# A change to a kernel

A Trainium2 kernel in Tile. Each change is traced through the code before it is run; then its result is given, and at the end why.

## The kernel

This version passes the check below. Parts that the changes do not touch are left out, as marked.

~~~python
from contextlib import ExitStack
import concourse.bass as bass
import concourse.tile as tile
from concourse import mybir
from concourse.bass import ds
from concourse.masks import make_identity
from concourse._compat import with_exitstack
F32 = mybir.dt.float32
I32 = mybir.dt.int32
BF16 = mybir.dt.bfloat16
FP16 = mybir.dt.float16
F32R = mybir.dt.float32r
AF = mybir.ActivationFunctionType
ALU = mybir.AluOpType
AX = mybir.AxisListType
ENG = mybir.EngineType
P = 128
D = 64
L = 3
T = 4
CH = T * P
# ... lines 22 to 25 left out
W = 32
BITS = 5
FAR = 2.0**100
GS = 4
LB = 4
FB = 4
BW = 4
SL = 16
WINDOWS = 22
SLOTS = WINDOWS * SL
BINS = 25
KEYED = 12
PART = SLOTS - 2 * P
# ... lines 39 to 44 stand in the diff
PAIRS = (P // (2 * SL), WINDOWS // 2, WINDOWS // 2)
LEAD = 8
REACH = (392, 416, 456, CH)
def slot(j):
    return j % 2 * (LB // 2) + j // 2
@with_exitstack
def general_path(
    ctx: ExitStack,
    tc: tile.TileContext,
# ... lines 54 to 69 left out
):
    nc = tc.nc
    N = out.shape[0]
    NB = x.shape[0] // P
    NC = dst.shape[0]
    GS = 4
    groups = [(g, min(GS, NB - g)) for g in range(0, NB, GS)]
    J = -(-NC * NB // P)
    const = ctx.enter_context(tc.tile_pool(name="const", bufs=1))
    dram = ctx.enter_context(tc.tile_pool(name="dram", bufs=1, space=bass.MemoryType.DRAM))
    state = ctx.enter_context(tc.tile_pool(name="state", bufs=1))
    psum = ctx.enter_context(tc.tile_pool(name="psum", bufs=2, space=bass.MemoryType.PSUM))
    def ps(tag):
        return psum.tile([P, 512], F32, tag=tag, name=f"ps_{tag}")
    ident = const.tile([P, P], F32, name="ident")
    make_identity(nc, ident)
    wcat = const.tile([D, L, 3 * D], F32, name="wcat")
    bcat = const.tile([P, L, 3 * D], F32, name="bcat")
    for i, (w, b) in enumerate(((Wv, bv), (Wk, bk), (Ws, bs))):
# ... lines 89 to 101 left out
    pw = ps("a")
    for i in range(L):
        nc.vector.tensor_copy(ev[:D, i, :], ident[:D, :D])
        nc.vector.tensor_copy(eq[:, i, :D], ident[:D, :D])
        nc.tensor.transpose(pw[:D, i * D : (i + 1) * D], we[:, i, :], ident[:D, :D])
# ... lines 107 to 112 left out
    src_sb = const.tile([P, NC * T], I32, name="src_sb")
# ... lines 114 to 122 left out
    with tc.tile_pool(name="plan", bufs=1) as plan:
        NK = -(-NC // P)
        rows = plan.tile([P, NK, CH], I32, name="rows")
        first = plan.tile([P, NK], F32, name="first")
        last = plan.tile([P, NK], F32, name="last")
# ... lines 128 to 135 left out
        base = plan.tile([P, NB], F32, name="base")
        nc.gpsimd.iota(base, pattern=[[P, NB]], base=0, channel_multiplier=0, allow_small_or_imprecise_dtypes=True)
        chunk = plan.tile([P, NK], F32, name="chunk")
        nc.gpsimd.iota(chunk, pattern=[[P, NK]], base=0, channel_multiplier=1, allow_small_or_imprecise_dtypes=True)
# ... lines 140 to 158 left out
        ones = plan.tile([NB, P], F32, name="ones")
# ... lines 160 to 173 left out
        shift = plan.tile([P, NB], F32, name="shift")
# ... lines 175 to 180 left out
        nc.gpsimd.iota(pair, pattern=[[1, J]], base=0, channel_multiplier=J, allow_small_or_imprecise_dtypes=True)
# ... lines 182 to 185 left out
        for b in range(NB - 1):
            past = plan.tile([P, J], F32, tag="past", bufs=2, name="past")
# ... lines 188 to 190 left out
        both = plan.tile([P, J, 2], I32, name="both")
# ... lines 192 to 213 left out
        nc.scalar.activation(var, var, AF.Sqrt, bias=eps, scale=1.0 / D)
# ... lines 215 to 219 left out
    for layer in range(L):
        table = dram.tile([NB * P, 2 * D], F32, name=f"table{layer}")
        with tc.tile_pool(name=f"node{layer}", bufs=2) as work:
            for g, n in groups:
# ... lines 224 to 236 left out
                for j in range(0, n, 2):
# ... lines 238 to 243 left out
                    bias = bcat[:, layer : layer + 1, :].to_broadcast([P, m, 3 * D])
# ... lines 245 to 254 left out
        with tc.tile_pool(name=f"ahead{layer}", bufs=1) as ahead, tc.tile_pool(name=f"edge{layer}", bufs=2) as work:
# ... lines 256 to 277 left out
            def attend(pipe, iv, loaded):
                feat, to, _ = loaded
# ... lines 280 to 334 left out
        with tc.tile_pool(name=f"post{layer}", bufs=2) as work:
# ... lines 336 to 365 left out
    with tc.tile_pool(name="end", bufs=1) as work:
# ... lines 367 to 404 left out
):
    nc = tc.nc
    N = out.shape[0]
    NB = x.shape[0] // P
    NC = dst.shape[0]
    NK = -(-NC // P)
# ... lines 411 to 425 left out
    const = ctx.enter_context(tc.tile_pool(name="const", bufs=1))
    dram = ctx.enter_context(tc.tile_pool(name="dram", bufs=1, space=bass.MemoryType.DRAM))
# ... lines 428 to 435 left out
    small = ctx.enter_context(tc.tile_pool(name="small", bufs=3))
    gates = ctx.enter_context(tc.tile_pool(name="gates", bufs=8 * LB))
    nodes = ctx.enter_context(tc.tile_pool(name="nodes", bufs=2))
    first_layer = ctx.enter_context(ExitStack())
    sorts = first_layer.enter_context(tc.tile_pool(name="sorts", bufs=2))
    def ps(tag):
        return psum.tile([P, 512], F32, tag=tag, name=f"ps_{tag}", bufs={"a": 2, "x": 2}.get(tag, 1))
    NT = NC // LB
    U0 = LEAD
    assert 2 * (WINDOWS - 1) + BW < NB <= 2 * BINS and NT % TURN == 0 and U0 % TURN == 0 and REST * LB == P
    EARLY = -(-(2 * (2 * PAIRS[0] - 1) + BW) // GS) * GS
# ... lines 447 to 449 left out
    def placed(layer, k):
        return k < NT and (layer > 0 or k >= U0)
    eaS = dram.tile([NC, D, CH], F32, name="eaS")
    eaP = dram.tile([NT, P, LB * T * D], F32, name="eaP")
    toS = dram.tile([NT, P, CH], BF16, name="toS")
    keyS = dram.tile([KEYED, NT // TURN + 1, TURN, LB, 2 * SL], FP16, name="keyS")
    xts = [x] + [dram.tile([NB * P, D], F32, name=f"x{i}") for i in range(1, L)]
    HEAD = U0 * LB * T
    src_a = const.tile([P, HEAD], I32, name="src_a")
    nc.sync.dma_start(src_a, src[:, :HEAD])
    src_b = const.tile([P, NC * T], I32, name="src_b")
    loaded, spares = {}, {}
    def fetch(layer, k):
        c0, m = batches[k]
# ... lines 464 to 470 left out
        if not placed(layer, k):
            nc.sync.dma_start(
                feat[:, :m, :, 1].rearrange("p c t d -> p (c t) d"),
                ea[c0 : c0 + m].rearrange("c (t p) d -> p (c t) d", p=P),
            )
        loaded[layer, k] = feat
        if layer and placed(layer, k):
            spares[layer, k] = later.tile([P, D], F32, name="few", bufs=FB + 1)
# ... lines 479 to 485 left out
    def indices(layer, k, c, t):
        if not placed(layer, k):
            return (src_a if not layer and k < U0 else src_b), k * LB * T + c * T + t
        return src_b, k * LB * T + (LB - 1 if c is None else t * LB + c)
# ... lines 490 to 500 left out
    def settle(layer, k):
        if layer and placed(layer, k):
            for c in range(LB):
                nc.scalar.copy(
# ... lines 505 to 507 left out
    def await_turn(layer, k):
        those = rows_wanted(layer, k)
        pending.extend((layer, k, c, t, k * LB + i * LB / len(those)) for i, (c, t) in enumerate(those))
    def release(layer, upto, copy=nc.vector.tensor_copy):
        while pending and pending[0][0] == layer and pending[0][4] < upto - 0.01:
            layer, k, c, t, _ = pending.pop(0)
            index, i = indices(layer, k, c, t)
            gate = gates.tile([P, 1], I32, name="gate")
            copy(gate, index[:, i : i + 1])
            take(layer, k, c, t, gate)
    ident = const.tile([P, P], F32, name="ident")
# ... lines 519 to 532 stand in the diff
        nc.sync.dma_start(rows[k][:n, :], dst[k * P : k * P + n, :])
        if not k:
            nc.scalar.dma_start(src_b, src)
    spare_rows = rows_now[:D, NB - 3 * L :, :]
    ke = spare_rows[:, : 2 * L].rearrange("p (h l) d -> p h l d", h=2)
    nc.scalar.dma_start(ke[:, 0], Wk.rearrange("l i o -> i l o"))
    nc.scalar.dma_start(ke[:, 1], We.rearrange("l i o -> i l o"))
    wq = spare_rows[:, 2 * L :]
# ... lines 541 to 563 left out
    spans = dram.tile([NK * P, 2], F32, name="spans")
    places = dram.tile([NC, BITS + 1, CH], BF16, name="places")
    base = const.tile([1, len(batches)], I32, name="base")
    spare_row = nodes.tile([P, 2, GS, R], F32, name="both", bufs=1).rearrange("p h j c -> p (h j c)")
    assert 5 * NC <= 4 * GS * R and NC <= GS * P
    ends = spare_row[0:1, : 2 * NC].rearrange("o (c two) -> o c two", two=2)
# ... lines 570 to 573 left out
    qq = dram.tile([P, (NB + 1) * P + BACK], F32, name="qq")
    sk = state.tile([P, NB, D + 1], F32, name="sk")
    eps = const.tile([P, 1], F32, name="eps")
    def locate(k, m):
        half = CH // 2
        for i in range(2):
            at = slice(k * CH + i * half, k * CH + (i + 1) * half)
            room = nodes.tile([P, 2, GS, P], F32, name="w", bufs=1).rearrange("p h j c -> p (h j c)")
# ... lines 582 to 605 stand in the diff
        nc.vector.tensor_copy(
            code[slot(j) * W : (slot(j) + 1) * W, j * W : j * W + BITS + 1],
            bit[slot(j) * W : (slot(j) + 1) * W, :],
        )
    pc = ps("a")
    nc.tensor.transpose(pc[:, :P], code, ident)
    codeT = const.tile([P, P], BF16, name="codeT")
    nc.vector.tensor_scalar(codeT, pc[:, :P], FAR, None, ALU.mult)
    tos = [const.tile([P, CH], BF16, name=f"to{i}") for i in range(2)]
# ... lines 615 to 620 left out
    for k in range(NK):
        n = min(P, NC - k * P)
        nc.vector.tensor_reduce(span[:n, k, 0:1], rows[k][:n, :], AX.X, ALU.min)
        nc.vector.tensor_reduce(span[:n, k, 1:2], rows[k][:n, :], AX.X, ALU.max)
    nc.vector.tensor_scalar(span, span, float(N), None, ALU.min)
    nc.scalar.dma_start(qq[:, BACK + NB * P :], empty[:, :P])
    nc.scalar.dma_start(qq[:, :BACK], empty[:, :BACK])
    nc.sync.dma_start(spans.rearrange("(k p) two -> p k two", p=P), span)
    nc.sync.dma_start(
        ends.rearrange("p c two -> p (c two)"), spans[:NC, :].rearrange("(o c) two -> o (c two)", o=1)
    )
    fours = sorts.tile([P, 2 * T * D], F32, name="eN", bufs=1)
    fours = fours[:, :P].rearrange("p (a j) -> p a j", j=LB)
    nc.vector.tensor_copy(fours, ident[:, ::LB].unsqueeze(2).to_broadcast([P, P // LB, LB]))
    nc.vector.tensor_copy(low[:, :NK], span[:, :, 0])
    nc.vector.tensor_copy(low[:, NK:], count)
    pc = ps("a")
    nc.tensor.matmul(pc[:, : NK + 1], fours.rearrange("p a j -> p (a j)"), low, start=True, stop=True)
    nc.vector.tensor_tensor(own, count, pc[:, NK : NK + 1], ALU.subtract)
    nc.vector.tensor_scalar(own, own, float(STRIDE), -float(BACK), ALU.mult, ALU.add)
    nc.vector.tensor_scalar(low[:, :NK], pc[:, :NK], own, None, ALU.add)
    def mask_out(k):
        n = min(P, NC - k * P)
        nc.vector.tensor_scalar(
            start[:n, k * CH : (k + 1) * CH], rows[k][:n], float(N), low[:n, k : k + 1], ALU.min, ALU.subtract
# ... lines 646 to 648 left out
    def widen(i):
        pw = ps("a")
        for h in range(2):
            nc.tensor.transpose(pw[:D, h * D : (h + 1) * D], ke[:, h, i, :], ident[:D, :D])
        room = sorts.tile([P, 2 * T * D], F32, name="eN", bufs=1)
        e, wqT = room[:D, :P], room[:D, P : P + D]
        nc.vector.tensor_copy(e, pw[:D, :P])
        nc.tensor.transpose(pw[:D, P : P + D], wq[:, i, :], ident[:D, :D])
        nc.vector.tensor_copy(wqT, pw[:D, P : P + D])
        nc.tensor.matmul(pw[:D, 2 * P : 3 * P], wqT, e, start=True, stop=True)
        nc.vector.tensor_scalar(eq[:, i, :], pw[:D, 2 * P : 3 * P], D**-0.5, None, ALU.mult)
        nc.tensor.matmul(pw[:, 3 * P : 3 * P + 1], e, bqT[:, i : i + 1], start=True, stop=True)
        nc.vector.tensor_scalar(be[:, i : i + 1], pw[:, 3 * P : 3 * P + 1], D**-0.5, None, ALU.mult)
        nc.tensor.matmul(pw[:D, P + D : P + D + 1], wqT, bkT[:, i : i + 1], start=True, stop=True)
        nc.tensor.matmul(
            pw[:, P + D + 1 : P + D + 2],
            bqT[:, i : i + 1].to_broadcast([D, P]),
# ... lines 666 to 669 left out
        nc.vector.tensor_scalar(ws[:, i, D:], pw[:D, P + D : P + D + 1], D**-0.5, None, ALU.mult)
        nc.vector.tensor_scalar(sb[:, i, D:], pw[:, P + D + 1 : P + D + 2], D**-0.5, None, ALU.mult)
    def judge():
        for _ in range(3):
            yield
        first, last = ends[:, :, 0], ends[:, :, 1]
        odd = nodes.tile([P, GS * P], F32, name="wT", bufs=1)[0:1].bitcast(BF16)[:, : 2 * NC]
        odd = odd.rearrange("o (k c) -> o k c", k=2)
        nc.vector.memset(odd, 0.0)
        limit = spare_row[0:1, 2 * NC :].bitcast(mybir.dt.int16)[:, :NC]
        nc.vector.memset(limit, 0.0)
        for (g, n), c in zip(groups, done):
            if c < NC:
                nc.vector.memset(limit[:, c:], float((g + n) * P))
                yield
        nc.vector.tensor_tensor(odd[:, 0, :], limit, first, ALU.is_gt)
        yield
        nc.vector.memset(limit, float((GS - 1) * P))
        for k in range(2, len(groups) + 1):
            nodes_ready = (groups[k][0] - 1) * P if k < len(groups) else NB * P
            nc.vector.memset(limit[:, LB * k :], float(nodes_ready))
            yield
        nc.vector.tensor_tensor(odd[:, 1, :], first, limit, ALU.is_gt)
        nc.vector.tensor_tensor(odd[:, 0, :], odd[:, 0, :], odd[:, 1, :], ALU.max)
        for j in range(LB):
            here = limit[:, j::LB]
            nc.vector.tensor_scalar(
                here, first[:, ::LB][:, : here.shape[1]], float(STRIDE * j - BACK), None, ALU.add
            )
        nc.vector.tensor_tensor(odd[:, 1, :], limit, first, ALU.is_gt)
        nc.vector.tensor_tensor(odd[:, 0, :], odd[:, 0, :], odd[:, 1, :], ALU.max)
        yield
        nc.vector.scalar_tensor_tensor(odd[:, 1, :], last, -float(W), limit, ALU.add, ALU.is_ge)
        nc.vector.tensor_tensor(odd[:, 0, :], odd[:, 0, :], odd[:, 1, :], ALU.max)
        yield
        if NC > 2:
            nc.vector.tensor_tensor(odd[:, 1, : NC - 2], last[:, : NC - 2], limit[:, 2:], ALU.is_ge)
        nc.vector.tensor_reduce(worst, odd.rearrange("o k c -> o (k c)"), AX.X, ALU.max)
# ... lines 708 to 856 stand in the diff
        yield
    moved = set()
    coded = set()
    class Move:
        def __init__(self, k, n):
            self.k, self.c0 = k, k * LB
            self.raw, self.rest, self.eT = [None, None], [None, None], [None, None]
            self.stamp = stamps[n % 2]
            self.hits = {}
        def load(self, i):
            self.raw[i] = sorts.tile([P, 2 * T * D], F32, name="raw", bufs=4)
            nc.sync.dma_start(
                self.raw[i].rearrange("p (c d) -> p c d", d=D),
                ea[self.c0 + 2 * i : self.c0 + 2 * i + 2].rearrange("c (t p) d -> p (c t) d", p=P),
            )
        def part(self, i, n):
            words = self.rest[i] if n else self.raw[i]
            return words.bitcast(BF16).rearrange("p (e two) -> p e two", two=2)[:, :, 0 if n == 2 else 1]
        def prepare(self, t, i):
            if t == 1:
                self.rest[i] = sorts.tile([P, 2 * T * D], F32, name="rest", bufs=4)
                nc.vector.tensor_tensor(self.rest[i], self.raw[i], self.part(i, 0), ALU.subtract)
                if not i:
# ... lines 880 to 889 stand in the diff
            t = T - 1 - s
            for c in range(2 * i, 2 * i + 2):
                hit = sorts.tile([P, REACH[t]], BF16, name=f"hit{t}", bufs=LB)
                at = self.at + c * T + t
                nc.vector.tensor_scalar(hit, ruler[:, : REACH[t]], self.pos[:, at : at + 1], None, ALU.is_equal)
                self.hits[t, c] = hit
        def products(self, ts):
            if ts[0] == T - 1:
                self.px = [ps("x") for _ in range(2)]
            for t in ts:
                for i in range(2):
                    for part in range(3):
                        for j in range(2):
                            nc.tensor.matmul(
                                self.px[i][j * D : (j + 1) * D, : REACH[t]],
# ... lines 905 to 909 left out
        def codes(self, ts):
            if ts[0] == T - 1:
                self.pm = ps("m")
            for t in ts:
                for c in range(LB):
                    nc.tensor.matmul(
                        self.pm[c * W : (c + 1) * W, : REACH[t]],
                        self.stamp[:, c * T + t, :],
# ... lines 918 to 921 left out
        def drain(self):
            self.to = sorts.tile([P, CH], BF16, name="to", bufs=1)
            nc.scalar.copy(self.to, self.pm)
            for i in range(2):
                self.eT[i] = sorts.tile([P, CH], F32, name="eT")
                nc.scalar.copy(self.eT[i], self.px[i])
            nc.scalar.dma_start(toS[self.k], self.to)
            for i in range(2):
                c = self.c0 + 2 * i
                nc.scalar.dma_start(eaS[c : c + 2].rearrange("c d e -> (c d) e"), self.eT[i])
        def across(self, i):
            pn = ps("ma"[i])
            for t in range(T):
                nc.tensor.transpose(pn[:, t * P : (t + 1) * P], self.eT[i][:, t * P : (t + 1) * P], ident)
            eN = sorts.tile([P, 2 * T * D], F32, name="eN", bufs=1)
            nc.scalar.copy(
                eN.rearrange("p (j t d) -> p t j d", j=2, d=D), pn.rearrange("p (t j d) -> p t j d", j=2, d=D)
            )
            nc.scalar.dma_start(eaP[self.k, :, 2 * i * T * D : 2 * (i + 1) * T * D], eN)
        def index(self):
            k = self.k
            pa = ps("a")
            pi = pa[:, : 1 + (T - 1) * LB]
            pk = pa[:LB, W : W + KEYED * 2 * SL]
            nc.tensor.matmul(pk, keyc, self.to[:, : KEYED * 2 * SL], start=True, stop=True)
# ... lines 947 to 950 left out
            for c in range(LB):
                nc.tensor.matmul(
                    pi[c * REST : (c + 1) * REST, 0:1], self.to[:, SLOTS : 3 * P], pickc[:, c : c + 1], start=True, stop=True
                )
            nc.vector.tensor_scalar(
                src_b[:, k * LB * T + LB - 1 : (k + 1) * LB * T], pi, float(N - 1), None, ALU.min
            )
            key = small.tile([LB, KEYED, 2 * SL], FP16, name="key", bufs=1)
            nc.scalar.copy(
                key.rearrange("c (b a) e -> c a b e", b=TURN), pk.rearrange("c (a b e) -> c a b e", b=TURN, e=2 * SL)
            )
            r = k % TURN
            for phases, job in ((slice(0, r + 1), k // TURN + 1), (slice(r + 1, TURN), k // TURN)):
                if phases.start < phases.stop:
                    those = slice(phases.start * KEYED // TURN, phases.stop * KEYED // TURN)
                    nc.scalar.dma_start(keyS[those, job, r].rearrange("q c e -> c q e"), key[:, those])
            coded.add(k)
    def sorter():
        ks = list(range(U0, NT)) + list(range(U0))
        moves = [Move(k, n) for n, k in enumerate(ks)]
        marked = []
        for move in moves:
            g = move.c0 // GC
            if not marked or marked[-1][0] != g:
                marked.append((g, move))
        halves = [(t, i) for t in range(T) for i in range(2)]
        for i in range(2):
# ... lines 978 to 984 stand in the diff
            moves[0].row(*half)
        for i in range(2):
            moves[1].load(i)
        yield
        marking = iter(())
        prior = None
        for n, move in enumerate(moves):
            after = moves[n + 1] if n + 1 < len(moves) else None
# ... lines 993 to 1005 stand in the diff
            yield
            move.codes((3, 2))
            next(marking, None)
            if prior:
                prior.across(1)
                moved.add(prior.k)
# ... lines 1012 to 1019 stand in the diff
            move.codes((1, 0))
            move.products((1, 0))
            if after:
                for t, i in halves[4:6]:
                    after.prepare(t, i)
                    if n + 2 < len(moves):
                        moves[n + 2].load(i)
            move.drain()
            yield
            prior = move
        prior.index()
        for i in range(2):
# ... lines 1032 to 1041 stand in the diff
    def split(layer, g, n):
        y = rows_now[:, g : g + n]
        those = halves[g >= EARLY][:, g - EARLY * (g >= EARLY) :][:, :n]
        nc.scalar.copy(those[:, :, 0], y)
        nc.vector.tensor_tensor(those[:, :, 1], y, those[:, :, 0], ALU.subtract)
        for b in range(g, g + n):
            halved[b] = layer
    def opening():
        those = [(g, n) for g, n in groups if g < EARLY]
        for g, n in those:
# ... lines 1052 to 1054 left out
        for g, n in those:
            split(0, g, n)
            yield
    def halve(layer, most):
        for g, n in groups:
            if most and g < 2 * (WINDOWS - 1) + BW and halved.get(g, 0) < layer < L and (layer - 1, g) in written:
                split(layer, g, n)
                most -= 1
    class Picker:
        def __init__(self, layer):
            self.layer = layer
            low = 0 if layer else U0
            self.jobs = []
            for k in range(low - TURN + 1, NT):
                for q in range(PAIRS[layer]):
                    if q % TURN == k % TURN:
                        self.jobs.append((k, max(k, low), min(k + TURN, NT), q))
            self.loads, self.aims = list(self.jobs), list(self.jobs)
            self.keys, self.hots = {}, {}
            self.aimed = 0
        def load(self):
            while self.loads and len(self.keys) < (7 if self.layer else 3):
                _, k0, k1, q = job = self.loads[0]
                if not self.layer and not coded.issuperset(range(k0, k1)):
                    return
                shape = [P, TURN * LB * 2 * SL]
                if self.layer:
                    key = later.tile(shape, FP16, name="key", bufs=7)
                else:
                    key = picks.tile(shape, FP16, name="key", bufs=3)
                a, b = self.span(job)
                nc.sync.dma_start(
                    key[:, a * 2 * SL : b * 2 * SL],
# ... lines 1088 to 1090 left out
                self.loads.pop(0)
        def span(self, job):
            _, k0, k1, _ = job
            return (0, TURN * LB) if k1 - k0 == TURN else (k0 % TURN * LB, ((k1 - 1) % TURN + 1) * LB)
        def aim(self):
# ... lines 1096 to 1098 left out
            job = self.aims.pop(0)
# ... lines 1100 to 1103 left out
            for h in range(BW):
                hot = pool.tile([P, TURN * LB, 2, SL], F32R, name="hot", bufs=BW)
                nc.vector.tensor_scalar(
                    hot[:, a:b].rearrange("p k w e -> p (k w e)"),
                    self.keys[job][:, a * 2 * SL : b * 2 * SL],
# ... lines 1109 to 1121 left out
        def bank(self, k, tag="x"):
# ... lines 1123 to 1132 left out
            for w in range(2):
                for h in range(BW):
                    block = 2 * (2 * q + w) + h
# ... lines 1136 to 1143 left out
            t, at = q // TURN, q % TURN * 2 * SL
# ... lines 1145 to 1149 left out
        def naturals(self, k, tags):
# ... lines 1151 to 1153 left out
            for ts, tag in (((0, 1), tags[0]), ((2,), tags[1])) if self.layer else (((0,), tags[0]),):
                n = P if ts[0] < 2 else PART
                pn = ps(tag)[:n, : len(ts) * LB * D].rearrange("p (t c d) -> p t c d", t=len(ts), d=D)
# ... lines 1157 to 1161 left out
                those = found[:n, :, ts[0] : ts[-1] + 1, 0]
# ... lines 1163 to 1211 left out
    def norm(t, n, i, more=False):
# ... lines 1213 to 1233 left out
        both = nodes.tile([P, 2, GS, R], F32, name="both", bufs=1)
# ... lines 1235 to 1326 left out
    def advance(those=None):
        those = active if those is None else those
# ... lines 1329 to 1331 left out
    class Unit:
# ... lines 1333 to 1365 left out
        def turned(self, back):
            kept = eaS[self.c : self.c + self.m].rearrange("c d e -> d c e")
            here = self.featT[D:, : self.m, :]
# ... lines 1369 to 1372 left out
        def turn(self, i, after=lambda: None):
# ... lines 1374 to 1407 left out
            top = small.tile([P, 1], F32, name="most")
# ... lines 1409 to 1411 left out
        def exps(self):
            n = self.rows
            self.prob = work.tile([P, CH], F32, name="prob", bufs=1)
            nc.scalar.activation(
# ... lines 1416 to 1418 left out
                bias=self.part[:n, P : P + 1],
                accum_out=self.part[:n, P + 1 : P + 2],
            )
        def weights(self):
# ... lines 1423 to 1427 left out
            copy = nc.vector.tensor_copy if self.layer else nc.scalar.copy
# ... lines 1429 to 1445 left out
        def store(self):
            for h in range(min(2, self.m)):
                n = (self.m - h + 1) // 2 * W
                at = slot(h) * W
# ... lines 1450 to 1462 left out
    for _ in first:
        pass
    for _ in rest:
# ... lines 1466 to 1497 left out
    def room(layer, k):
# ... lines 1499 to 1501 left out
        for _ in range(n):
# ... lines 1503 to 1519 left out
        def scores(self, to, bank="s", exps=True):
# ... lines 1521 to 1533 left out
        for _ in range(n):
# ... lines 1535 to 1537 left out
        for _ in range(n):
# ... lines 1539 to 1542 left out
    for layer in range(L):
# ... lines 1544 to 1547 left out
        def drip(u, n=1):
            points[0] += n
            lead = 2 * LB if not layer else min(2 * LB, LB + u)
            most = LB * (T - 1) if not layer else LB + 1
# ... lines 1552 to 1554 left out
        for u in range(NU - 3):
# ... lines 1556 to 1559 left out
            if waiting:
                active.append(waiting.pop(0))
# ... lines 1562 to 1612 left out
        more = layer + 1 < L
        for _ in sorting:
# ... lines 1615 to 1652 left out
        last = chunks[layer, u + 2]
# ... lines 1654 to 1709 left out
def kernel_body(tc: tile.TileContext, *args):
    nc = tc.nc
    with tc.tile_pool(name="flag", bufs=1) as pool:
# ... lines 1713 to 1719 left out
def kernel(**inputs):
# ... lines 1721 to 1724 left out
    N, E = x.shape[0], src.shape[0]
    NP, NC = -(-N // P) * P, -(-E // CH)
# ... lines 1727 to 1739 left out
    args = [nc.dram_tensor(n, a.shape, mybir.dt.from_np(a.dtype), kind="ExternalInput").ap() for n, a in arrays.items()]
    args.append(nc.dram_tensor("out_0", (N, D), F32, kind="ExternalOutput").ap())
# ... lines 1742 to 1745 left out
~~~

## The check

Each version is built for the chip and then run in the instruction-level simulator with its race detector on. The run must end, and the outputs must be finite and agree with the reference within bounds. A version can fail by a data race, a semaphore race, a deadlock, NaN or inf, wrong values, a read of memory that it has not written, or a refusal by the build. The simulator fills memory that was never written with NaN and refuses most reads of bytes that still belong to an earlier tile. Tile gives a tile its slot at its first write; tiles of one tag take their slots in the order in which the code first writes them, while other ready work may be reordered; a deadlock over slots is found when the kernel is built. The race detector takes semaphore waits and drains, with what follows from them, as order. Queue order serves between TensorE's matmuls and transposes, except in the row-tile case below; on another engine it does not order a compute instruction's write after an earlier compute instruction's read, whatever the distance. It also counts as data races, when nothing orders them, two engines on one PSUM bank and 32-partition quadrant, reads included; two matmuls from different row tiles of one tiling mode into one bank and quadrant; and two Pool instructions in which different Q7 cores both read or both write the same 16 partitions, the cores being counted from each operand's start partition. A wait on an engine's compute instruction covers its earlier compute instructions. Most reads of SBUF or PSUM bytes last written under another tensor's name are refused, padding included.

## Change 1, to the kernel above

~~~diff
--- before.py
+++ after.py
@@ -39,6 +39,7 @@
 REST = P - PART
 TURN = 4
 GC = 16
+RANKED = 96
 ROWS = 8
 STRIDE = W // 2
 BACK = 8
@@ -519,14 +520,12 @@
     make_identity(nc, ident)
     count = const.tile([P, 1], F32, name="count")
     nc.gpsimd.iota(count, pattern=[[0, 1]], base=0, channel_multiplier=1, allow_small_or_imprecise_dtypes=True)
-    spot = const.tile([P, T], F32, name="spot")
-    nc.gpsimd.iota(spot, pattern=[[P, T]], base=SLOTS, channel_multiplier=1, allow_small_or_imprecise_dtypes=True)
     ruler = const.tile([P, CH], FP16, name="ruler")
     nc.gpsimd.iota(ruler, pattern=[[1, CH]], base=0, channel_multiplier=0, allow_small_or_imprecise_dtypes=True)
     rank = const.tile([P, BW], F32, name="rank")
     nc.gpsimd.iota(rank, pattern=[[P, BW]], base=0, channel_multiplier=1, allow_small_or_imprecise_dtypes=True)
-    slab = const.tile([P, BINS + 1], FP16, name="slab")
-    nc.gpsimd.iota(slab, pattern=[[1, BINS + 1]], base=-1, channel_multiplier=0, allow_small_or_imprecise_dtypes=True)
+    least = const.tile([P, WINDOWS + 1], F32, name="least")
+    nc.gpsimd.iota(least, pattern=[[SL, WINDOWS + 1]], base=-1, channel_multiplier=0, allow_small_or_imprecise_dtypes=True)
     rows = [start[:, k * CH : (k + 1) * CH].bitcast(I32) for k in range(NK)]
     for k in range(NK):
         n = min(P, NC - k * P)
@@ -582,24 +581,27 @@
             place = room[:, :half]
             bits = room[:, half : half + (BITS + 1) * half // 2].bitcast(BF16)
             bits = bits.rearrange("p (b e) -> p b e", b=BITS + 1)
-            nc.vector.memset(bits[:m, BITS, :], 1.0)
+            nc.vector.memset(bits[:m, 0, :], 1.0)
             for b in reversed(range(BITS)):
                 here = start[:, at] if b == BITS - 1 else place
-                nc.vector.tensor_scalar(bits[:m, b, :], here[:m], 2.0**b, None, ALU.is_ge)
+                nc.vector.tensor_scalar(bits[:m, 1 + b, :], here[:m], 2.0**b, None, ALU.is_ge)
                 if b:
-                    nc.vector.scalar_tensor_tensor(place[:m], bits[:m, b, :], -(2.0**b), here[:m], ALU.mult, ALU.add)
+                    nc.vector.scalar_tensor_tensor(
+                        place[:m], bits[:m, 1 + b, :], -(2.0**b), here[:m], ALU.mult, ALU.add
+                    )
             nc.sync.dma_start(places[k * P : k * P + m, :, i * half : (i + 1) * half], bits[:m])
             yield
     own = const.tile([P, 1], F32, name="own")
     nc.vector.tensor_copy(own, count)
     bit = const.tile([P, BITS + 1], F32, name="bit")
     for b in (6, 5) + tuple(reversed(range(BITS))):
-        h = bit[:, min(b, BITS) : min(b, BITS) + 1]
+        row = b + 1 if b < BITS else 0
+        h = bit[:, row : row + 1]
         nc.vector.tensor_scalar(h, own, 2.0**b, None, ALU.is_ge)
         nc.vector.scalar_tensor_tensor(own, h, -(2.0**b), own, ALU.mult, ALU.add)
-    nc.vector.tensor_reduce(bit[:, BITS:], bit[:, :BITS], AX.X, ALU.add)
-    nc.vector.tensor_scalar(bit[:, BITS:], bit[:, BITS:], -1.0, None, ALU.mult)
-    nc.vector.tensor_scalar(bit[:, :BITS], bit[:, :BITS], 2.0, -1.0, ALU.mult, ALU.add)
+    nc.vector.tensor_reduce(bit[:, 0:1], bit[:, 1:], AX.X, ALU.add)
+    nc.vector.tensor_scalar(bit[:, 0:1], bit[:, 0:1], -1.0, None, ALU.mult)
+    nc.vector.tensor_scalar(bit[:, 1:], bit[:, 1:], 2.0, -1.0, ALU.mult, ALU.add)
     code = const.tile([P, P], F32, name="code")
     nc.vector.memset(code, 0.0)
     for j in range(LB):
@@ -708,149 +710,154 @@
     ve = const.tile([P, L, D], F32, name="ve")
     bvb = const.tile([P, L, D], F32, name="bvb")
     gb = const.tile([P, L - 1, 2, D], F32, name="gb")
-    ROW_ONE, ROW_P, ROW_H, ROW_B = BITS, BITS + 1, BITS + 2, BITS + 3
-    assert NT * LB <= NC and U0 >= 1
-    NG = -(-NT * LB // GC)
-    few = const.tile([P, 2, NG], F32, name="few")
-    fewest = const.tile([1, 2, NG], F32, name="fewest")
+    ROW_ONE, ROW_P, ROW_H, ROW_B = 0, BITS + 1, BITS + 2, BITS + 3
+    assert NT * LB <= NC and U0 >= 1 and NT * LB % GC == 0 and U0 * LB % GC == 0
+    ranks, rank_of = [], {}
+    subgroups = list(range(U0 * LB, NT * LB, GC))
+    for c0 in subgroups:
+        if not ranks or ranks[-1][1] == RANKED:
+            ranks.append(([], 0))
+        those, n = ranks.pop()
+        ranks.append((those + [(n, c0)], n + GC))
+    those, n = ranks.pop()
+    head = [(i, i) for i in range(0, U0 * LB, GC)]
+    ranks.append((head + [(r + U0 * LB, c0) for r, c0 in those], n + U0 * LB))
+    assert ranks[-1][1] <= P and U0 * LB % W == 0
+    for i, (those, n) in enumerate(ranks):
+        for r, c0 in those:
+            rank_of[c0 // GC] = i, r
+    lacks = const.tile([P, len(ranks)], F32, name="lacks")
     worst = const.tile([1, 1], F32, name="worst")
-    needs = const.tile([P, T], F32, name="needs")
+    most = const.tile([P, T], F32, name="reach")
     same = const.tile([P, P], BF16, name="same")
-    shift = const.tile([P, BINS], FP16, name="shift")
-    carry = sorts.tile([P, GC, BINS], FP16, name="carry", bufs=1)
-    climb = sorts.tile([P, GC, BINS], FP16, name="climb", bufs=1)
-    tri = const.tile([P, P], BF16, name="tri")
-    ones = const.tile([P, P], BF16, name="ones")
+    past = const.tile([P, CH], BF16, name="past")
     keyc = const.tile([P, LB], BF16, name="keyc")
     pickc = const.tile([P, LB], BF16, name="pickc")
     twice = const.tile([P, D], F32R, name="twice")
     kept = {0: const.tile([P, TURN * LB, P], F32R, name="kept0")}
     stamps = [const.tile([P, LB * T, W], BF16, name=f"stamp{i}") for i in range(2)]
     def tools():
-        nc.vector.memset(ones, 1.0)
         for t in range(T):
-            nc.vector.memset(needs[:, t : t + 1], float(P * (t + 1) + SLOTS - REACH[t]))
+            nc.vector.memset(most[:, t : t + 1], float(REACH[t] - 1))
+        nc.vector.memset(lacks, 0.0)
         nc.vector.tensor_copy(same, ident)
-        nc.vector.memset(shift, -float(SL) - 1.0)
-        nc.vector.memset(shift[:, WINDOWS:], -1.0)
-        nc.vector.memset(shift[:, WINDOWS + 1 :], 984.0)
-        nc.vector.memset(carry, 1.0)
-        nc.vector.memset(carry[:, :, 0], 0.0)
-        nc.vector.memset(climb, float(SL))
-        nc.vector.memset(climb[:, :, 0], -2000.0)
-        nc.vector.tensor_scalar(tri, ruler[:, :P], count, None, ALU.is_ge)
+        nc.vector.tensor_scalar(past, ruler, count, None, ALU.is_ge)
         nc.vector.tensor_tensor(twice, ident[:, :D], ident[:, D:], ALU.add)
         at = [ident[:, i::W] for i in range(ROW_B + 1)]
-        nc.vector.scalar_tensor_tensor(keyc, at[ROW_H], float(P), at[ROW_P], ALU.mult, ALU.add)
+        nc.vector.scalar_tensor_tensor(keyc, at[ROW_H], 2.0 * P, at[ROW_P], ALU.mult, ALU.add)
         nc.vector.scalar_tensor_tensor(pickc, at[ROW_B], float(P), at[ROW_P], ALU.mult, ALU.add)
         for stamp in stamps:
             nc.vector.memset(stamp, 0.0)
             nc.vector.memset(stamp[:, :, ROW_ONE], 1.0)
     marks = {}
+    ranked = {}
+    def ranking(i):
+        those, n = ranks[i]
+        seat = sorts.tile([P, CH], FP16, name="seat")[:n]
+        half = sorts.tile([P, T, P], FP16, name="half", bufs=1)
+        bins = sorts.tile([P, CH], FP16, name="bins", bufs=1)[:n]
+        served = sorts.tile([P, WINDOWS + 2], F32, name="served", bufs=1)
+        room = sorts.tile([P, 2 * T * D], F32, name="eN", bufs=1).bitcast(I32)
+        runs = []
+        for r, c0 in those:
+            if runs and runs[-1][1] + runs[-1][2] == c0:
+                runs[-1][2] += GC
+            else:
+                runs.append([r, c0, GC])
+        for r, c0, m in runs:
+            v = room[:, : m * T]
+            nc.vector.tensor_scalar(v, src_b[:, c0 * T : (c0 + m) * T], P.bit_length(), None, ALU.logical_shift_right)
+            nc.vector.tensor_copy(half[:, :, r : r + m], v.rearrange("p (c t) -> p t c", t=T))
+        pc = ps("a")[:n]
+        for t in range(T):
+            nc.tensor.matmul(pc[:, t * P : (t + 1) * P], half[:, t, :n], same, start=True, stop=True)
+        nc.scalar.copy(bins, pc)
+        nc.vector.tensor_scalar(seat, bins, float(WINDOWS), 1000.0, ALU.is_gt, ALU.mult)
+        nc.vector.memset(served[:, 0:1], -1.0)
+        def kinds_of(h):
+            kinds = sorts.tile([P, T, P], FP16, name="kinds", bufs=1)[:, :, :n]
+            nc.vector.tensor_scalar(kinds, half[:, :, :n], float(h), None, ALU.is_equal)
+            return kinds
+        kinds = kinds_of(0)
+        yield
+        for h in range(WINDOWS + 1):
+            pc = ps("a")[:n]
+            for t in range(T):
+                nc.tensor.matmul(
+                    pc[:, t * P :], kinds[:, t], past[:, : CH - t * P], start=(t == 0), stop=(t == T - 1)
+                )
+            order = sorts.tile([P, CH], FP16, name="order", bufs=1)[:n]
+            nc.scalar.activation(order, pc, AF.Identity, bias=served[:n, h : h + 1])
+            nc.vector.tensor_scalar(
+                served[:n, h + 1 : h + 2],
+                pc[:, CH - 1 :],
+                served[:n, h : h + 1],
+                float(SL * min(h + 1, WINDOWS) - 1),
+                ALU.add,
+                ALU.min,
+            )
+            if h < WINDOWS:
+                kinds = kinds_of(h + 1)
+            yield
+            nc.vector.scalar_tensor_tensor(order, bins, float(h), order, ALU.is_equal, ALU.mult)
+            nc.vector.tensor_tensor(seat, seat, order, ALU.add)
+            yield
+        left = sorts.tile([P, CH], FP16, name="order", bufs=1)[:n]
+        nc.vector.tensor_scalar(bins, bins, float(WINDOWS - 1), float(SL), ALU.min, ALU.mult)
+        nc.vector.scalar_tensor_tensor(left, seat, -float(SL), bins, ALU.add, ALU.is_ge)
+        nc.vector.tensor_tensor_scan(bins, left, left, float(SLOTS - 1), ALU.add, ALU.max)
+        yield
+        nc.vector.copy_predicated(seat, left.bitcast(mybir.dt.uint16), bins)
+        spans = small.tile([P, WINDOWS + 1 + T], F32, name="spare")[:n]
+        nc.vector.tensor_tensor(spans[:, : WINDOWS + 1], served[:n, 1:], least[:n], ALU.subtract)
+        nc.vector.tensor_tensor(spans[:, WINDOWS + 1 :], most[:n], bins[:, P - 1 :: P], ALU.subtract)
+        nc.vector.tensor_reduce(lacks[:n, i : i + 1], spans, AX.X, ALU.min)
+        ranked[i] = seat
+        yield
     def mark(g):
-        c0 = g * GC
-        m = min(GC, NT * LB - c0)
+        c0, m = g * GC, GC
         k, r0 = c0 // P, c0 % P
         S = src_b[:, c0 * T : (c0 + m) * T]
-        misc = sorts.tile([P, ROWS, GC * T], BF16, name="misc")[:, :, : m * T]
-        pos = sorts.tile([P, GC * T], F32, name="pos")[:, : m * T]
-        spare = sorts.tile([P, 5, GC * T], F32, name="spare", bufs=1)[:, :, : m * T]
-        kinds = sorts.tile([P, T, BINS + 1, GC], FP16, name="kinds", bufs=1)[:, :, :, :m]
-        counts = sorts.tile([P, 2, GC * BINS], FP16, name="bins", bufs=1)[:, :, : m * BINS]
+        misc = sorts.tile([P, ROWS, GC * T], BF16, name="misc")
+        pos = sorts.tile([P, GC * T], F32, name="pos")
+        spare = sorts.tile([P, 4, GC * T], F32, name="spare", bufs=1)
         by = "p (c t) -> p c t"
-        n = m * T
-        taken, own, whole, v, bins = [spare[:, i] for i in range(5)]
-        whole, block, bins = [t.bitcast(I32) for t in (whole, v, bins)]
+        whole, block, bins = [spare[:, i].bitcast(I32) for i in range(3)]
+        v, nearer = spare[:, 0], spare[:, 3]
         nc.vector.tensor_scalar(whole, S, P - 1, None, ALU.bitwise_and)
         nc.vector.tensor_copy(misc[:, ROW_P - 1], whole)
         nc.vector.tensor_scalar(block, S, P.bit_length() - 1, None, ALU.logical_shift_right)
         nc.vector.tensor_copy(misc[:, ROW_B - 1], block)
         nc.vector.tensor_scalar(bins, S, P.bit_length(), None, ALU.logical_shift_right)
-        half = misc[:, ROW_H - 1]
-        nc.vector.tensor_copy(half, bins)
-        yield
-        nc.vector.tensor_tensor(
-            kinds,
-            half.rearrange("p (c t) -> p t c", t=T).unsqueeze(2).to_broadcast([P, T, BINS + 1, m]),
-            slab.unsqueeze(1).unsqueeze(3).to_broadcast([P, T, BINS + 1, m]),
-            ALU.is_equal,
-        )
-        yield
-        pc = ps("a")[:, : m * BINS]
+        nc.vector.tensor_scalar(bins, bins, WINDOWS - 1, None, ALU.min)
+        nc.vector.scalar_tensor_tensor(nearer, block, 0.5, bins, ALU.mult, ALU.subtract)
+        yield
+        i, row = rank_of[g]
+        seat = ranked[i]
+        pn = ps("a")
+        each = pn[:, : 2 * T * W].rearrange("p (k t c) -> p k t c", k=2, t=T)
+        s0, w0 = row // W * W, r0 // W * W
+        s1, w1 = min(s0 + W, ranks[i][1]), min(w0 + W, NC - k * P)
         for t in range(T):
             nc.tensor.matmul(
-                pc.rearrange("p (c h) -> p h c", h=BINS), ones, kinds[:, t, :BINS], start=(t == 0), stop=(t == T - 1)
+                each[:, 0, t, : s1 - s0], seat[s0:s1, t * P : (t + 1) * P], same[s0:s1, s0:s1], start=True, stop=True
             )
-        below, lift = [counts[:, i] for i in range(2)]
-        flat = "p c h -> p (c h)"
-        nc.vector.tensor_tensor_scan(below, carry[:, :m].rearrange(flat), pc, 0.0, ALU.mult, ALU.add)
-        yield
-        nc.vector.tensor_tensor_scan(lift, climb[:, :m].rearrange(flat), below, 0.0, ALU.add, ALU.max)
-        nc.vector.scalar_tensor_tensor(lift, below, float(SL), lift, ALU.add, ALU.subtract)
-        lift = lift.rearrange("p (c h) -> p c h", h=BINS)
-        nc.vector.tensor_reduce(few[:, 1, g : g + 1], lift[:, :, : BINS - 1], AX.XY, ALU.min)
-        below = below.rearrange("p (h c) -> p h c", h=BINS)
-        nc.vector.tensor_tensor(
-            below, lift.rearrange("p c h -> p h c"), shift.unsqueeze(2).to_broadcast([P, BINS, m]), ALU.add
-        )
-        yield
-        for t in reversed(range(T)):
-            pc = ps("a")[:, : m * BINS].rearrange("p (h c) -> p h c", h=BINS)
-            for i in range(t + 1):
-                nc.tensor.matmul(pc, ones if i < t else tri, kinds[:, i, 1:], start=(i == 0), stop=False)
-            nc.tensor.matmul(pc, ones[0:1, :], below[0:1], start=False, stop=True)
-            nc.vector.tensor_tensor(kinds[:, t, 1:], pc, kinds[:, t, 1:], ALU.mult)
-            yield
-        pc = ps("a")[:, :n]
-        for h in range(BINS):
-            nc.tensor.matmul(
-                pc.rearrange(by, t=T).rearrange("p c t -> p t c"), same, kinds[:, :, 1 + h], start=(h == 0), stop=(h == BINS - 1)
+            nc.tensor.transpose(
+                each[:, 1, t, : w1 - w0],
+                start[w0:w1, k * CH + t * P : k * CH + (t + 1) * P],
+                ident[w0:w1, w0:w1],
             )
-        flags = kinds[:, :, 0].rearrange("p t c -> p c t")
-        nc.vector.tensor_scalar(flags, pc.rearrange(by, t=T), float(SL), None, ALU.is_lt)
-        nc.vector.tensor_scalar(bins, bins, WINDOWS - 1, None, ALU.min)
-        nc.vector.scalar_tensor_tensor(own, bins, float(SL), pc, ALU.mult, ALU.add)
-        nc.vector.tensor_scalar(taken, pc, 0.0, 2.0, ALU.is_lt, ALU.mult)
-        nc.vector.tensor_tensor(taken, taken, block, ALU.add)
-        nc.vector.scalar_tensor_tensor(half, bins, -2.0, taken, ALU.mult, ALU.add)
-        yield
-        yield
-        pc = ps("a")[:, :n]
-        at = pc.rearrange(by, t=T)
-        for t in range(T):
-            for i in range(t + 1):
-                nc.tensor.matmul(
-                    at[:, :, t], ones if i < t else tri, kinds[:, i, 0], start=(i == 0), stop=(i == t)
-                )
-        v = spare[:, 3]
-        nc.vector.tensor_tensor(v.rearrange(by, t=T), at, needs.unsqueeze(1).to_broadcast([P, m, T]), ALU.subtract)
-        nc.vector.tensor_reduce(few[:, 0, g : g + 1], v, AX.X, ALU.min)
-        nc.vector.tensor_tensor(
-            taken.rearrange(by, t=T), spot.unsqueeze(1).to_broadcast([P, m, T]), at, ALU.subtract
-        )
-        nc.vector.tensor_tensor(own, own, taken, ALU.subtract)
-        nc.vector.tensor_tensor(own.rearrange(by, t=T), own.rearrange(by, t=T), flags, ALU.mult)
-        nc.vector.tensor_tensor(pos, own, taken, ALU.add)
-        yield
-        v = v.rearrange(by, t=T)
-        pn = ps("a")
-        w0 = r0 // W * W
-        w = min(W, NC - k * P - w0)
-        place = pn[:, : T * w].rearrange("p (t c) -> p c t", t=T)[:, r0 - w0 : r0 - w0 + m]
-        for t in range(T):
-            nc.tensor.transpose(
-                pn[:, t * w : (t + 1) * w],
-                start[w0 : w0 + w, k * CH + t * P : k * CH + (t + 1) * P],
-                ident[w0 : w0 + w, w0 : w0 + w],
-            )
-        nc.vector.tensor_copy(v, place)
-        yield
+        nc.vector.tensor_copy(pos.rearrange(by, t=T), each[:, 0, :, row - s0 : row - s0 + m].rearrange("p t c -> p c t"))
+        nc.vector.tensor_copy(v.rearrange(by, t=T), each[:, 1, :, r0 - w0 : r0 - w0 + m].rearrange("p t c -> p c t"))
+        yield
+        own = spare[:, 1]
+        nc.vector.scalar_tensor_tensor(own, bins, -float(SL), pos, ALU.mult, ALU.add)
+        nc.vector.scalar_tensor_tensor(misc[:, ROW_H - 1], own, 0.0, nearer, ALU.is_lt, ALU.add)
         for b in reversed(range(BITS)):
-            here = v
-            row = misc[:, b].rearrange(by, t=T)
-            nc.vector.tensor_scalar(row, here, 2.0**b, None, ALU.is_ge)
+            row = misc[:, b]
+            nc.vector.tensor_scalar(row, v, 2.0**b, None, ALU.is_ge)
             if b:
-                nc.vector.scalar_tensor_tensor(v, row, -(2.0**b), here, ALU.mult, ALU.add)
+                nc.vector.scalar_tensor_tensor(v, row, -(2.0**b), v, ALU.mult, ALU.add)
             if b == 2:
                 yield
         marks[g] = misc, pos
@@ -880,10 +887,7 @@
                     misc, self.pos = marks[self.c0 // GC]
                     self.at = (self.c0 % GC) * T
                     spots = slice(self.at, self.at + LB * T)
-                    nc.vector.tensor_copy(self.stamp[:, :, :BITS], misc[:, :BITS, spots].rearrange("p r c -> p c r"))
-                    nc.vector.tensor_copy(
-                        self.stamp[:, :, ROW_P : ROW_B + 1], misc[:, BITS:, spots].rearrange("p r c -> p c r")
-                    )
+                    nc.vector.tensor_copy(self.stamp[:, :, 1 : 1 + ROWS], misc[:, :, spots].rearrange("p r c -> p c r"))
             elif t == 2:
                 nc.vector.tensor_tensor(self.part(i, 2), self.rest[i], self.part(i, 1), ALU.subtract)
         def row(self, s, i):
@@ -978,7 +982,14 @@
             moves[0].load(i)
         tools()
         yield
-        yield from mark(marked.pop(0)[0])
+        for i, _ in enumerate(ranking(0)):
+            if i % 4 == 3:
+                yield
+        begun = 1
+        orders = ranking(begun)
+        for _ in mark(marked.pop(0)[0]):
+            pass
+        yield
         for half in halves:
             moves[0].prepare(*half)
         for half in halves[:4]:
@@ -993,13 +1004,21 @@
             if not n or moves[n - 1].c0 // GC != move.c0 // GC:
                 for _ in marking:
                     pass
-                marking = mark(marked.pop(0)[0]) if marked else iter(())
-            next(marking, None)
+                marking = iter(())
+                if marked:
+                    g = marked.pop(0)[0]
+                    if rank_of[g][0] > begun - 1:
+                        for _ in orders:
+                            pass
+                        begun += 1
+                        orders = ranking(begun) if begun < len(ranks) else iter(())
+                    marking = mark(g)
+            next(orders, None)
             if prior:
                 prior.index()
                 prior.across(0)
-            next(marking, None)
             yield
+            next(orders, None)
             for half in halves[4:]:
                 move.row(*half)
             move.products((3, 2))
@@ -1012,8 +1031,9 @@
             if after:
                 for half in halves[:4]:
                     after.prepare(*half)
-            next(marking, None)
             yield
+            if n % 2:
+                next(orders, None)
             if after:
                 for half in halves[:4]:
                     after.row(*half)
@@ -1032,10 +1052,13 @@
             prior.across(i)
         moved.add(prior.k)
         yield
-        nc.sync.dma_start(fewest, few[P - 1 :, :, :])
+        bad = small.tile([P, len(ranks)], BF16, name="bad")
+        nc.vector.tensor_scalar(bad, lacks, 0.0, None, ALU.is_lt)
+        pc = ps("a")[:1, : len(ranks)]
+        nc.tensor.matmul(pc, past[:, P : P + 1], bad, start=True, stop=True)
         last = small.tile([1, 1], F32, name="least")
-        nc.vector.tensor_reduce(last, fewest.rearrange("o k g -> o (k g)"), AX.X, ALU.min)
-        nc.vector.tensor_scalar(last, last, 0.0, None, ALU.is_lt)
+        nc.vector.tensor_reduce(last, pc, AX.X, ALU.max)
+        nc.vector.tensor_scalar(last, last, 0.0, None, ALU.is_gt)
         nc.vector.tensor_tensor(worst, worst, last, ALU.max)
         nc.vector.tensor_copy(irregular, worst)
     halved = {}
~~~

### Trace

1. Hunks in order.
- `RANKED = 96` added.
- `spot` and `slab` go; `least` [P, 23] F32 comes, by iota.
- `locate` and `bit`: the ones row moves from index 5 to 0, the bits to 1..5.
- `ROW_ONE` becomes 0. New: `ranks`, `rank_of`, `lacks`, `most`, `past`, `ranking(i)` (tags seat, half, bins, served, eN, kinds, order, PSUM tag "a"). `mark` is rewritten: one `ps("a")` tile takes matmuls and transposes through `each`.
- The stamp copy becomes one copy into columns 1..8.
- `sorter`: `ranking(0)` is drained first, `orders` is stepped inside the loop.
- The ending test uses `bad`, a matmul and a reduce in place of the `fewest` DMA.

2. Row layout. `bits[:, 0]` is 1 and `bits[:, 1+b]` is bit b. `bit[:, 0]` is scratch for b = 6, 5, then receives the negated sum of columns 1..5. In the stamp, column 0 is `ROW_ONE`; `misc` rows 0..4 go to columns 1..5; `misc[ROW_P-1]` = row 5 goes to column 6 = `ROW_P`, row 6 to 7 = `ROW_H`, row 7 to 8 = `ROW_B`. All 8 `misc` rows are written in `mark`. The three layouts agree. Lines 615 to 620, which set up `tos`, are left out.

3. `keyc` and `ROW_H`. Old: key = 128·(block − 2·bins + 2·[spilled]) + p. New: `nearer` = 0.5·block − min(bins, 21), plus 1 when `own` = pos − 16·bins < 0, times 256. That product is 128·block − 256·bins + 256·[own<0], equal to the old value. Halves are exact in bf16.

4. The rank groups. U0·LB = 8·4 = 32, so `subgroups` begin at c0 = 32 in steps of 16. NT is not given by printed lines. Rank 0 holds (r, c0) = (0,32), (16,48), (32,64), (48,80), (64,96), (80,112). Rank 1 holds (0,128), (16,144) and on. The last rank puts head rows (0,0), (16,16) first and shifts the others by 32. The bound 2·21+4 < NB gives more than 46 node blocks, and `orders = ranking(1)` is stepped, so at least two ranks exist.

5. `ranking` writes before reads. `half[:, :, r:r+m]` is written for every run and the runs cover 0..n; only `[:, :, :n]` is read. `room` offers 512 I32 columns, and m·T is at most 128·4 = 512. `served[:, 0:1]` is memset; column h+1 is written at trip h and read at h+1; columns 1..23 are all written before `spans` reads them. `spans` has 23+4 columns, both parts written. `lacks` is memset in `tools()` before any ranking. No unwritten byte is read here.

6. The counting matmuls. `past[p, j]` = (j ≥ p). At t = 0, `start=True` writes all 512 columns of the bank for n partitions. At t = 1..3 the output `pc[:, t*P:]` has 384, 256, 128 columns and accumulates on bits set at t = 0. Column j then holds the count of edges at positions ≤ j in bin h. All operands start at partition 0 with 128 rows, a single row tile. With `served` = −1 at h = 0 the first edge gets seat 0; the clamp 16(h+1)−1 caps the carry. Counts stay at or under about 860 and `seat` under 2048, exact in FP16.

7. Are the live tags safe? `order` (bufs=1) is written before a `yield` and consumed after; only `ranking` uses it, and one ranking runs at a time since the old `orders` is drained before the next begins. `pc` is read by the activation and the `served` update before the `yield`; Tile serialises those two engines on the bank. `seat` has 2 slots: rank i+2 first writes after `begun` advances on a mark of rank i+1, when `marking` of rank i has been drained. `src_b` overwrite by `index`: a ranking reads all its columns in its first step. For the last rank that includes chunks 0..31, whose moves come last. No hazard follows.

8. The mixed PSUM tile in `mark`. `each` = `pn[:, :256]`, one bank of 512 F32. For each t the code issues
`matmul(each[:, 0, t, :s1-s0], seat[s0:s1, ...], same[s0:s1, s0:s1])` then `transpose(each[:, 1, t, :w1-w0], start[w0:w1, ...], ident[w0:w1, w0:w1])`.
The Trainium skill, page "TensorE: Matmul & The Clock Gate", states that the row of the tile position comes from the start partition of the operands. So the matmul uses row tile s0 and the transpose row tile w0, both with 32 rows and 128 output partitions. Are s0 and w0 equal?
- g = 2: c0 = 32, r0 = 32, w0 = 32; `rank_of[2]` = (0, 0), s0 = 0. They differ.
- g = 3: r0 = 48, w0 = 32; row 16, s0 = 0. They differ.
- g = 4: w0 = 64, row 32, s0 = 32. g = 7: r0 = 112, w0 = 96, row 80, s0 = 64.
- g = 8: c0 = 128, r0 = 0, w0 = 0; rank 1 row 0 (s0 = 0), or row 32 if rank 1 is the last.
- g = 0, last marks: w0 = 0, s0 = 0, equal.
The first mark traced is g = 2, since `ks` begins at U0 = 8, c0 = 32.

9. What orders those two writes? Both are TensorE instructions into the same tile, disjoint columns (0..127 and 128..255), all four quadrants of one bank. Neither reads what the other writes; the inputs `seat`, `same`, `start`, `ident` are ready from other engines, so no semaphore wait on TensorE completion lies between them. They sit back to back on the queue, eight instructions alternating row tile 0 and row tile 32. The Trainium skill, page "PSUM — Partial Sum Buffer", states that different row tiles cannot access one bank at the same time and that software must synchronise them. The check counts two matmuls from different row tiles of one tiling mode into one bank and quadrant as a race, and denies queue order across row tiles. A transpose is a matmul in transpose mode. Both have K = 32 and 128 output partitions, so the tiling mode is the same. The old `mark` put only the w0 transposes into `pn`, one row tile. The pair at g = 2, t = 0 is an unordered bank conflict.

10. The remaining places. `start=True` on each write clears bits only, and nothing accumulates in `each`, so the values survive. The final matmul uses `past[:, 128:129]`, all ones, against `bad` BF16, one output partition. Operand legality: the `half` × `same` matmul pairs FP16 with BF16; the Trainium skill does not say whether that mix is refused. `scalar_tensor_tensor(nearer, block, 0.5, bins, ...)` reads I32 and writes F32, converted by the fp32 ALU. `copy_predicated` has a uint16 view of a 0/1 FP16 mask, both from partition 0. Space: `carry`, `climb`, the old `kinds` (3328 B) and `bins` leave; the new tiles add about 6 KiB, close to even.

11. Weighing. A build refusal over the mixed dtypes or `copy_predicated` would come earlier but rests on no printed rule. The conflict of step 9 follows from constants alone, in the first `mark`, on every schedule. The forecast is a data race on the PSUM bank `pn` between row tiles 0 and 32.

Verdict before the run: it fails with a data race (chance of passing: 12 in 100).

### Result

The version failed with a data race.

~~~text
PsumBankConflict: PSUM bank conflict (core 0): PE WRITE(ps_a_967) and the earlier PE WRITE(ps_a_967) both use PSUM bank 1, partitions 0-31, and nothing orders them: the earlier instruction is PE instruction #260 and engine PE is only synchronized with PE instructions through #258. PSUM collision: two Tensor Engine matmuls from different row tiles (stationary operands at SBUF partitions 0 and 32, tiling mode 32x128) write the same PSUM bank quadrant (partitions 0-127 and 0-127) without ordering. The PE array runs different row tiles of one tiling mode concurrently; on trn2 this is NRT error 1004 (PSUM_COLLISION) at 4 or more fp32 columns per matmul and silently wrong sums at 1-2 columns.
Prior Instruction I-968 :  PE Matmult out=[dt.float32@ps_a_967_set:[[512, 128], [1, 32]]] in=[dt.bfloat16@same_277_set:[[128, 32], [1, 32]], dt.float16@seat_561_set:[[512, 32], [1, 128]]] start_tensor_calc=True stop_tensor_calc=True tile_size=(32, 128) tile_position=(0, 0) ldweights=False 
Current Instruction I-969 :  PE Matmult out=[dt.float32@ps_a_967_set+128:[[512, 128], [1, 32]]] in=[dt.float32@ident_114_set+4128:[[128, 32], [1, 32]], dt.float32@start_104_set+65536:[[2048, 32], [1, 128]]] start_tensor_calc=True stop_tensor_calc=True is_transpose=True tile_size=(32, 128) tile_position=(32, 0) 
~~~

## Trying a fix

Step 9 found it: I-968 reads `seat` and `same` at partition 0, I-969 `ident` and `start` at partition 32, mode 32x128, and both write `ps_a_967`, bank 1. A repair must give each row tile its own PSUM tile; tag "a" has two slots.

~~~diff
--- before.py
+++ after.py
@@ -835,19 +835,20 @@
         i, row = rank_of[g]
         seat = ranked[i]
-        pn = ps("a")
-        each = pn[:, : 2 * T * W].rearrange("p (k t c) -> p k t c", k=2, t=T)
+        seats = ps("a")[:, : T * W].rearrange("p (t c) -> p t c", t=T)
         s0, w0 = row // W * W, r0 // W * W
         s1, w1 = min(s0 + W, ranks[i][1]), min(w0 + W, NC - k * P)
         for t in range(T):
             nc.tensor.matmul(
-                each[:, 0, t, : s1 - s0], seat[s0:s1, t * P : (t + 1) * P], same[s0:s1, s0:s1], start=True, stop=True
+                seats[:, t, : s1 - s0], seat[s0:s1, t * P : (t + 1) * P], same[s0:s1, s0:s1], start=True, stop=True
             )
+        nc.vector.tensor_copy(pos.rearrange(by, t=T), seats[:, :, row - s0 : row - s0 + m].rearrange("p t c -> p c t"))
+        places_in = ps("a")[:, : T * W].rearrange("p (t c) -> p t c", t=T)
+        for t in range(T):
             nc.tensor.transpose(
-                each[:, 1, t, : w1 - w0],
+                places_in[:, t, : w1 - w0],
                 start[w0:w1, k * CH + t * P : k * CH + (t + 1) * P],
                 ident[w0:w1, w0:w1],
             )
-        nc.vector.tensor_copy(pos.rearrange(by, t=T), each[:, 0, :, row - s0 : row - s0 + m].rearrange("p t c -> p c t"))
-        nc.vector.tensor_copy(v.rearrange(by, t=T), each[:, 1, :, r0 - w0 : r0 - w0 + m].rearrange("p t c -> p c t"))
+        nc.vector.tensor_copy(v.rearrange(by, t=T), places_in[:, :, r0 - w0 : r0 - w0 + m].rearrange("p t c -> p c t"))
         yield
         own = spare[:, 1]
~~~

The seat matmuls all use row tile s0 and the transposes all use w0, now in two live tiles and so two banks. A later tile in either slot waits for the vector copy, which waited for the writes. Each tile is written and read before the next use of tag "a", so no slot cycle forms and no PSUM is added. What remains is a fault that the early stop hid, in the ranking values or the left-out lines. Chance of passing: 82 in 100.

The patched version passed the check.

The run confirms that the conflict is gone and that no second fault shows on these inputs; the patched version was not run on a chip. The patch cures the fault. It gives up the interleaving of matmuls and transposes in one tile. "two live tiles and so two banks" is too strong: in the code `seats` is last used before `places_in` is written, so the two need not be live together, and a reused slot is safe through the wait for the copy. "A repair must give each row tile its own PSUM tile" is too strong as well: a wait between the matmuls of one row tile and the transposes of the other would also order them.

## Why change 1 failed

The rule comes from the Trainium skill, page "PSUM — Partial Sum Buffer": different row tiles cannot use one bank at the same time, and software must order them. The transposes also stand in the passing kernel, where they alone wrote `pn`, all from one row tile. The failing form would harm a chip: each of the two writes in the message has 32 fp32 columns, and that page reports error 1004 from 4 columns up.

The trace in hindsight. Steps 8 and 9 decided it, and both hold. Step 5 stands: `served` has 24 columns, and columns 0..23 are all written before `spans` reads 1..23. Step 2 rested on left-out `tos` lines; step 4 inferred two ranks without NT; step 10's space figure was an estimate. The failing run shows that the build accepted the FP16 × BF16 matmul, `copy_predicated` and the space. The patched version passed, so the check found nothing against the ranking or the ending test on these inputs.

To carry over. When a change adds a matmul on a slice of the operand partitions into a PSUM bank that other TensorE instructions also write, compute each instruction's row tile from its operand start partition, on every trip. Different row tiles of one tiling mode that write one bank and quadrant are not ordered by the queue, even on disjoint columns; a wait or an explicit drain between them, or separate banks, cures it.
